# A change to a kernel

A Trainium2 kernel in raw Bass. Each change is traced through the code before it is run; then its result is given, and at the end why.

## The inputs

From the reference program:

~~~python
kernel_name = 'mk_flamingo_gated_d1_seqx_r8_0825c8'
~~~

The reference program's inputs, by name, type and shape:

~~~text
x: float32 [16, 64, 256]
ctx_1024: float32 [16, 64, 128]
g_xattn: float32 [1]
g_ffn: float32 [1]
L0_xattn_Wq: float32 [256, 2048]
L0_xattn_Wk: float32 [128, 2048]
L0_xattn_Wv: float32 [128, 2048]
L0_xattn_Wo: float32 [2048, 256]
L0_xattn_gq: float32 [128]
L0_xattn_gk: float32 [128]
L0_ffn_ln1_w: float32 [256]
L0_ffn_ln2_w: float32 [256]
L0_ffn_wq: float32 [256, 2048]
L0_ffn_wk: float32 [256, 2048]
L0_ffn_wv: float32 [256, 2048]
L0_ffn_wo: float32 [2048, 256]
L0_ffn_gate_w: float32 [16, 256]
L0_ffn_eg_w: float32 [16, 176, 256]
L0_ffn_eu_w: float32 [16, 176, 256]
L0_ffn_ed_w: float32 [16, 256, 176]
L0_ffn_sg_w: float32 [352, 256]
L0_ffn_su_w: float32 [352, 256]
L0_ffn_sd_w: float32 [256, 352]
~~~

## The kernel

This version passes the check below. Parts that the changes do not touch are left out, as marked.

~~~python
from contextlib import ExitStack
import concourse.bass as bass
from concourse import mybir
F32 = mybir.dt.float32
F32R = mybir.dt.float32r
ALU = mybir.AluOpType
ACT = mybir.ActivationFunctionType
AX = mybir.AxisListType.X
P = 128
LN_EXP = "natural_log_exp_and_others"
SEQ = 64
HALVES = 2
class Counter:
    def __init__(self, sem):
        self.sem, self.n = sem, 0
    def mark(self, instruction):
        instruction.then_inc(self.sem, 1)
        self.n += 1
    def link(self, engine, instruction):
        self.mark(instruction)
        engine.wait_ge(self.sem, self.n)
class Unit:
    def __init__(self, plan, kind, half, offset, j=0):
        self.plan, self.kind, self.half, self.offset, self.j = plan, kind, half, offset, j
        self.count = plan.counts[kind]
        self.i = j * 2 + offset
        before = half * self.count + offset
        self.parity = before % 2
# ... lines 29 to 31 left out
        self.last = self.static and self.i == self.count - 1
        self.very_first = self.first and half == 0
# ... lines 34 to 37 left out
    def next(self):
        if not self.last:
            return Unit(self.plan, self.kind, self.half, self.offset + 1, self.j)
        if self.stage_number + 1 < len(self.plan.stages):
            return Unit(self.plan, *self.plan.stages[self.stage_number + 1], 0)
        return None
    def prev(self):
        if not self.first:
            return Unit(self.plan, self.kind, self.half, self.offset - 1, self.j)
        return self.plan.last_of(self.stage_number - 1)
# ... lines 48 to 54 left out
class Pair:
    def __init__(self, plan, kind, half, i):
        self.plan, self.kind, self.half, self.i = plan, kind, half, i
        self.count = plan.counts[kind]
        self.n = half * self.count + i + 1
        self.first, self.last = i == 0, i == self.count - 1
        self.very_first = self.first and half == 0
# ... lines 62 to 65 left out
    def next(self):
        if not self.last:
            return Pair(self.plan, self.kind, self.half, self.i + 1)
        return self.plan.first_of(self.stage_number + 1)
    def prev(self):
        if not self.first:
            return Pair(self.plan, self.kind, self.half, self.i - 1)
        return self.plan.last_of(self.stage_number - 1) if self.stage_number else None
    def of(self, h):
        return 2 * (self.n - 1) + h + 1
class Plan:
    def __init__(self, stages, counts, straight, pieces):
        self.stages, self.counts, self.straight, self.pieces = stages, counts, straight, pieces
    def unit(self, stage_number, i):
        kind, half = self.stages[stage_number]
# ... lines 81 to 85 left out
    def piece(self, u, slot=0):
# ... lines 87 to 102 left out
def plan_of(heads, chunks, shared_chunks):
    pieces = {}
    pairs = heads // 2
    def beside_chunks(half, start, names, step):
        for n, name in enumerate(names.split()):
            if name != "-":
                pieces["m", half, start + n, 0] = (name, step)
    def beside_pairs(kind, half, step, **places):
        for name, (i, slot) in places.items():
            pieces[kind, half, i, slot] = (name, step)
    beside_pairs("a", 0, ("x", 1), stats=(pairs - 5, 1), norm=(pairs - 4, 1), turn=(pairs - 3, 0))
    for kind, half in (("a", 1), ("b", 0)):
        beside_pairs(kind, half, ("y", half != 1), stats=(1, 1), norm=(2, 1), sums=(3, 0), root=(3, 1), scale=(4, 1),
# ... lines 116 to 122 stand in the diff
    stages = [(kind, half) for kind in "abm" for half in range(HALVES)]
    return Plan(stages, {"a": pairs, "b": pairs, "m": chunks}, chunks - shared_chunks - 1, pieces)
def flamingo_layer(nc, x, ctx_t, ctx, head_a, head_b, pair_v, chunk_m, small, out, shared_units):
    TOK, D = x.shape
    H = head_a.shape[0]
    C = ctx_t.shape[0]
    CH = chunk_m.shape[0]
    E = 16
# ... lines 131 to 133 left out
    HT = TOK // HALVES
    NT = HT // P
    KD = D // P
# ... lines 137 to 140 left out
    GROUPS = 2
# ... lines 142 to 147 left out
    PAIR = 2 * P
    MG, MU = 0, D
    M1, M2 = 2 * D, D
    SM_GQ, SM_GK, SM_LN1, SM_LN2, SM_GX, SM_GF, SM_GATE = 0, 1, 2, 4, 6, 7, 8
# ... lines 152 to 154 left out
    SM_W = SM_TIE + E * E
    with ExitStack() as stack:
# ... lines 157 to 160 left out
        def sem(name):
            return stack.enter_context(nc.semaphore(name))
        sm = sb("sm", [P, SM_W])
# ... lines 164 to 168 left out
        xt = sb("xt", [P, KD, HT])
# ... lines 170 to 188 left out
        wk_hi, wk_lo = halves_of("wk", [P, D])
        wo_hi, wo_lo = halves_of("wo", [P, D])
# ... lines 191 to 195 left out
        vs = [sb(f"vs{p}", [P, NT, PAIR]) for p in range(2)]
# ... lines 197 to 205 left out
        pv_hi, pv_lo = sb("pv_hi", [P, 2, HT], F32R), sb("pv_lo", [P, 2, HT], F32R)
# ... lines 207 to 220 left out
        bank_s, bank_t, bank_p = psum("bank_s"), psum("bank_t"), psum("bank_p")
        ld_small, ld_ctx, ld_gates = sem("ld_small"), sem("ld_ctx"), sem("ld_gates")
        ld_ctxt = [sem(f"ld_ctxt{h}") for h in range(HALVES)]
        ld_x = [[sem(f"ld_x{h}_{t}") for t in range(NT)] for h in range(HALVES)]
        ld_a1 = [sem(f"ld_a1_{p}") for p in range(2)]
        ld_a2 = [sem(f"ld_a2_{p}") for p in range(2)]
        ld_b1 = [sem(f"ld_b1_{p}") for p in range(2)]
        ld_b2 = [sem(f"ld_b2_{p}") for p in range(2)]
        ld_v = sem("ld_v")
        ld_m1 = [sem(f"ld_m1_{p}") for p in range(2)]
        ld_m2 = [sem(f"ld_m2_{p}") for p in range(2)]
        st_out = sem("st_out")
        def stage_sems(tag, names):
            return {n: sem(f"{tag}_{n}") for n in names.split()}
        A = stage_sems("a", "wq_hi wq_lo wk_hi wk_lo q_done k_done sq_q sq_k qt kt scores raw scaled max "
                       "sub exp sum inv norm t_done attn_t vo_done vo_hi vo_lo ssk_done ssq_done ln_q "
                       "ln_k r_k r_q pv_done pv_hi pv_lo wo_done")
        B = stage_sems("b", "wq_hi wq_lo wk_hi wk_lo wv_hi wv_lo wo_hi wo_lo q_done k_done v_done qt kt vs scores scaled "
                       "max sub exp sum inv norm t_done attn_t pv_done pv_hi pv_lo wo_done")
        M = stage_sems("m", "wg_hi wg_lo wu_hi wu_lo wd_hi wd_lo g_done u_done silu weighted hh hh_hi hh_lo down")
        dve, act = Counter(sem("dve_step")), Counter(sem("act_step"))
        pe_tr = sem("pe_tr")
        pe_gate = sem("pe_gate")
        pe_cw = sem("pe_cw")
        tok_ready = sem("tok_ready")
        cw_ready = sem("cw_ready")
        var_ready, rough = sem("var_ready"), sem("rough")
        y_ready = sem("y_ready")
        xt_ready, xt_hi_ready, xt_lo_ready = sem("xt_ready"), sem("xt_hi_ready"), sem("xt_lo_ready")
        logits_sub, logits_exp = sem("logits_sub"), sem("logits_exp")
        unit_w_ready = sem("unit_w_ready")
# ... lines 252 to 258 stand in the diff
        def sequence_at(u, t, s):
            if u.kind == "a":
                return t * SPB + s
            return t // 2 * 4 + s * 2 + t % 2
        def by_tile(ap):
            return ap.rearrange("p (h n q) -> p h n q", h=2, q=SEQ)
        def by_row(ap, row):
            return ap.rearrange("p h (b r n) -> p h b r n", r=SPB, n=P)[:, :, :, row, :]
        stages = {"a": A, "b": B, "m": M}
        plan = plan_of(H, CH, SHARED)
        STAGES = plan.stages
        PREP = {(step, half): n for n, (step, half) in enumerate((s_, h_) for s_ in "xyt" for h_ in range(HALVES))}
        piece_at, run_units = plan.piece, plan.run
        def turn_banks(u):
            return (bank_t, bank_p) if u.kind == "a" else (bank_p, bank_s if u.kind == "b" else bank_t)
# ... lines 274 to 279 left out
        def gate_bank(u):
            return (bank_q, bank_v)[u.parity]
        def up_bank(u):
            return (bank_k, bank_s)[u.parity]
        x_v = x.rearrange("(h t p) d -> h p t d", h=HALVES, p=P)
# ... lines 285 to 287 left out
        def _(sp):
# ... lines 289 to 298 left out
            def load_m1(u):
                sp.dma_start(raw_m1[u.parity][:], chunk_m[bass.ds(u.i, 1), :, 0:M1].rearrange("h p n -> p (h n)")).then_inc(ld_m1[u.parity], 16)
            def load_m2(u):
                sp.dma_start(raw_m2[u.parity][:], chunk_m[bass.ds(u.i, 1), :, M1:M1 + M2].rearrange("h p n -> p (h n)")).then_inc(ld_m2[u.parity], 16)
# ... lines 303 to 311 left out
            for h in range(2):
                load_a1(a0, h)
                if not h:
                    sp.dma_start(sm[:], small).then_inc(ld_small, 16)
# ... lines 316 to 319 left out
            def reload_a1(n):
                for h in range(2):
                    sp.wait_ge(A["wq_lo"], numbered("a", n - 1).of(h))
                    sp.wait_ge(A["wk_lo"], numbered("a", n - 1).of(h))
# ... lines 324 to 341 left out
            def reload_b1(n):
                for h in range(2):
                    sp.wait_ge(B["wq_lo"], numbered("b", n - 1).of(h))
                    sp.wait_ge(B["wk_lo"], numbered("b", n - 1).of(h))
                    load_b1(numbered("b", n), h)
            reload_b1(1)
            for n in range(1, HALVES * PAIRS):
                sp.wait_ge(B["wv_lo"], n)
                load_v(numbered("b", n))
                if n + 1 < HALVES * PAIRS:
                    reload_b1(n + 1)
                for h in range(2):
                    sp.wait_ge(B["wo_lo"], numbered("b", n - 1).of(h))
                    load_b2(numbered("b", n), h)
            def refill(half):
                def unit(u):
                    for load, users in ((load_m1, (M["wg_lo"], M["wu_lo"])), (load_m2, (M["wd_lo"],))):
# ... lines 359 to 368 left out
            for half in range(HALVES):
                refill(half)
            for half in range(HALVES):
                for b in range(2):
                    sp.wait_ge(out_ready, 2 * half + b + 1)
                    two = slice(2 * b, 2 * b + 1 if half and b else 2 * b + 2)
                    sp.dma_start(out_v[half, :, two], xs[:, half, two]).then_inc(st_out, 16)
# ... lines 376 to 384 stand in the diff
                        n += 1
                return last
            def tokens_hi(u):
                return lambda k: xt_hi[u.half][:, k, :]
            def tokens_lo(u):
                return lambda k: xt_lo[u.half][:, k, :]
            def await_acc(u, bank):
                if u.stage_number:
                    if u.kind == "m" and u.half:
                        pe.wait_ge(out_ready, bank + 1)
                    else:
                        pe.wait_ge(acc_free, 2 * u.stage_number - 1 + bank)
            def add_output(u, h, w_hi, w_lo, tiles_of=slice(NT)):
                hi, lo = pv_hi[:, h], pv_lo[:, h]
                for t in range(NT)[tiles_of]:
                    tok = slice(t * P, (t + 1) * P)
                    begins = u.first and (u.kind == "m" or not h) and t % 2 == 0
                    if begins:
                        await_acc(u, t // 2)
                    for n, (w, m) in enumerate(((hi, w_hi), (hi, w_lo), (lo, w_hi))):
                        last = nc.tensor.matmul(acc[t // 2][:, (t % 2) * D:(t % 2 + 1) * D], w[:, tok], m,
                                                start=begins and n == 0, stop=True, skip_group_check=True)
                    if u.kind == "m" and u.last and t == 1:
                        last.then_inc(down_part, 1)
                return last
            def output(u, h):
                if u.kind == "a":
                    pe.wait_ge(A["pv_lo"], u.of(1))
                    if u.weighs_values:
                        pe.wait_ge(A["vo_lo"], u.n)
                    add_output(u, h, vo_hi[:, 2 * u.i + h, :], vo_lo[:, 2 * u.i + h, :]).then_inc(A["wo_done"], 1)
                else:
# ... lines 417 to 422 stand in the diff
                    pe.wait_ge(M["hh_lo"], number)
                    last = add_output(u, u.parity, wo_hi[u.parity][:], wo_lo[u.parity][:], tiles_of)
                last.then_inc(M["down"], 1)
            def project_gate(u):
                if u.needs_tokens:
                    pe.wait_ge(xt_lo_ready, KD * u.tokens_number)
                if not u.in_first_pair:
# ... lines 430 to 440 stand in the diff
                    pe.wait_ge(xt_lo_ready, KD * u.tokens_number)
                if u.kind == "b" and h:
                    pe.wait_ge(B["qt"], u.of(0))
                pe.wait_ge(stage["wq_lo"], u.of(h))
                project(query_bank(u, h), wq_hi[h], wq_lo[h], tokens_hi(u), tokens_lo(u)).then_inc(stage["q_done"], 1)
            def project_keys(u, h):
                stage = stages[u.kind]
                pe.wait_ge(stage["wk_lo"], u.of(h))
                if h:
                    pe.wait_ge(stage["kt"], u.of(0))
                if u.kind == "a":
                    if u.needs_tokens and not h:
                        pe.wait_ge(ctxt_lo_ready, u.half + 1)
                    toks = slice(u.half * HT, (u.half + 1) * HT)
                    last = project(bank_k, wk_hi[h], wk_lo[h], lambda k: ctxt_hi[:, toks], lambda k: ctxt_lo[:, toks], 1)
                else:
                    last = project(bank_k, wk_hi[h], wk_lo[h], tokens_hi(u), tokens_lo(u))
                last.then_inc(stage["k_done"], 1)
            def project_values(u, second_tiles):
                pe.wait_ge(B["wv_lo"], u.n)
                if second_tiles:
                    pe.wait_ge(B["vs"], 2 * u.n - 1)
                for b in range(NT // 2):
                    t = b + second_tiles * (NT // 2)
                    n = 0
                    for k in range(KD):
# ... lines 467 to 473 left out
            def value_out(u):
                pe.wait_ge(A["kt"], u.of(1) + 2)
# ... lines 476 to 480 left out
            def norm_q(u):
                pe.wait_ge(A["sq_q"], u.of(1))
                pe.wait_ge(A["qt"], u.of(0))
# ... lines 484 to 489 left out
            def norm_k(u):
                pe.wait_ge(A["sq_k"], u.of(1))
# ... lines 492 to 495 left out
            def scores(u):
                stage = stages[u.kind]
                pe.wait_ge(stage["qt"], u.of(1))
                pe.wait_ge(stage["kt"], u.of(1))
# ... lines 500 to 526 left out
            def head_values(u):
                pe.wait_ge(B["vs"], 2 * u.n)
                pe.wait_ge(B["attn_t"], u.n)
                turned = rows_t[:].rearrange("p n h q -> p (n h q)")
                values = vs[u.n % 2]
                for g in range(G):
                    h, n = divmod(g, NT)
                    cols = slice(g * SEQ, (g + 1) * SEQ)
                    for c in range(P // SEQ):
                        width = slice(h * P + c * SEQ, h * P + (c + 1) * SEQ)
                        for r in range(SPB):
                            rows = slice(r * SEQ, (r + 1) * SEQ)
                            last = nc.tensor.matmul(value_bank(r)[c * SEQ:(c + 1) * SEQ, cols], values[rows, n, width],
                                                    turned[rows, cols], start=True, stop=True)
                last.then_inc(B["pv_done"], 1)
            def turn_tokens(step, banks):
                pe.wait_ge(tok_ready, PREP[step] + 1)
# ... lines 544 to 547 left out
            def prepare(u):
                piece, step = piece_at(u)
                if piece in ("turn", "logits", "spread") and u.kind == "b":
                    pe.wait_ge(B["scaled"], u.n)
                if piece == "turn":
                    turn_tokens(step, turn_banks(u))
                    return [(xt_lo_ready, KD * PREP[step] + k + 1) for k in range(KD)]
                if piece == "logits":
                    pe.wait_ge(xt_ready, step[1] + 1)
                    pe.wait_ge(xt_lo_ready, KD * (PREP[step] + 1))
                    for t in range(NT):
                        for k in range(KD):
                            last = nc.tensor.matmul(turn_banks(u)[1][:, t * E:(t + 1) * E], xt[:, k, t * P:(t + 1) * P],
                                                    sm[:, SM_GATE + k * E:SM_GATE + (k + 1) * E],
                                                    start=k == 0, stop=k == KD - 1)
                    last.then_inc(pe_gate, 1)
                    return [(xt_lo_ready, KD * (PREP[step] + 1)), (logits_sub, step[1] + 1)]
                if piece == "spread":
                    pe.wait_ge(cw_ready, step[1] + 1)
                    for g, bank in enumerate(turn_banks(u)):
                        experts = slice(g * E // GROUPS, (g + 1) * E // GROUPS)
                        for t in range(NT):
                            last = nc.tensor.transpose(bank[:, t * P:(t + 1) * P],
                                                       cw[:, t, experts, :].rearrange("p e n -> p (e n)"), ident)
                    last.then_inc(pe_cw, 1)
                    return [(unit_w_ready, step[1] + 1)]
                return []
            def release(held):
                for semaphore, value in held:
                    pe.wait_ge(semaphore, value)
            def cross_pair(u):
                prev, nxt = u.prev(), u.next()
# ... lines 580 to 584 left out
                if nxt.kind == "a":
                    if prev and prev.weighs_values:
                        pe.wait_ge(A["vo_lo"], prev.n)
# ... lines 588 to 593 left out
                held = prepare(u)
                if nxt.kind == "a":
                    project_queries(nxt, 1)
                if prev:
                    output(prev, 1)
                if nxt.kind == "a":
                    if u.weighs_values:
                        value_out(u)
                    release(held[:1])
                    turn_attn(u)
                    release(held[1:])
                    if not prev:
# ... lines 606 to 614 left out
            def self_pair(u):
                prev, nxt = u.prev(), u.next()
                scores(u)
                if prev.kind == "b":
                    head_values(prev)
                if nxt.kind == "b":
                    project_queries(nxt, 0)
                    project_keys(nxt, 0)
# ... lines 623 to 653 stand in the diff
            pe.wait_ge(ld_small, 16)
            start = plan.first_of(0)
            turn_tokens(("x", 0), (bank_p, bank_t))
            project_keys(start, 0)
            project_keys(start, 1)
            for h in range(2):
                project_queries(start, h)
# ... lines 661 to 665 left out
        def _(act_e):
            def rough_root(step):
                act_e.wait_ge(var_ready, PREP[step] + 1)
                act.link(act_e, nc.scalar.activation(st[:, 1, :], st[:, 0, :], ACT.Ln))
                nc.scalar.activation(st[:, 1, :], st[:, 1, :], ACT.Exp, scale=-0.5).then_inc(rough, 1)
            def mean_squares(source):
                for t in range(NT):
                    act.link(act_e, nc.scalar.activation(junk[:], source[:, t, :], ACT.Square, scale=float(D) ** -0.5,
                                                         accum_out=ms[:, t:t + 1]))
            def root_of_squares():
                act.link(act_e, nc.scalar.activation(st[:, 1, :], ms[:], ACT.Ln, bias=eps6[:, 0:1]))
# ... lines 677 to 684 stand in the diff
                        if kind == "x":
# ... lines 686 to 696 stand in the diff
                    rough_root(step)
                if piece == "root":
                    if u.kind == "m":
                        act_e.preload_act_table_set(LN_EXP)
                    root_of_squares()
                if piece == "sums":
                    if step[0] == "y":
                        act_e.wait_ge(y_ready, step[1] + 1)
                    else:
                        act_e.wait_ge(acc_free, STAGES.index(("b", step[1])) * 2 + 2)
# ... lines 707 to 712 stand in the diff
                if piece == "spread":
                    act_e.wait_ge(pe_cw, step[1] + 1)
                    for g, bank in enumerate(turn_banks(u)):
                        last = nc.scalar.activation(unit_w[step[1]][:, g, :], bank[:], ACT.Copy)
                    last.then_inc(unit_w_ready, 1)
            def square_q(u, h):
                act_e.wait_ge(A["q_done"], u.of(h))
                nc.scalar.activation(sq_q[:, h], query_bank(u, h)[:], ACT.Square, scale=SCALE).then_inc(A["sq_q"], 1)
            def take_k(u, h):
                stage = stages[u.kind]
                act_e.wait_ge(stage["k_done"], u.of(h))
                nc.scalar.activation(kt[:, h], bank_k[:], ACT.Copy).then_inc(stage["kt"], 1)
            def square_k(u, h):
                act_e.wait_ge(A["kt"], u.of(h))
                nc.scalar.activation(sq_k[:, h], kt[:, h], ACT.Square, scale=SCALE).then_inc(A["sq_k"], 1)
            def take_v(u, second_tiles):
# ... lines 729 to 732 left out
                nc.scalar.activation(vs[u.n % 2][:, at:at + NT // 2, :], bank_v[:].rearrange("p (t n) -> p t n", n=PAIR),
                                     ACT.Copy).then_inc(B["vs"], 1)
# ... lines 735 to 740 left out
            def root_q(u):
                act_e.wait_ge(A["ln_q"], u.n)
                nc.scalar.activation(r_q[:], ln_q[:], ACT.Exp, scale=-0.5).then_inc(A["r_q"], 1)
            def root_k(u):
                act_e.wait_ge(A["ln_k"], u.n)
                nc.scalar.activation(r_k[:], ln_k[:], ACT.Exp, scale=-0.5).then_inc(A["r_k"], 1)
# ... lines 747 to 770 left out
            def gate(u):
                act_e.wait_ge(M["g_done"], u.done())
                if not u.very_first:
                    act_e.wait_ge(M["weighted"], u.done(1))
                nc.scalar.activation(gs, gate_bank(u)[:], ACT.Silu).then_inc(M["silu"], 1)
            def split_hidden(u):
                if u.in_first_pair:
                    act_e.wait_ge(B["wo_done"], plan.last_of(u.stage_number - 1).of(u.i))
                else:
                    act_e.wait_ge(M["down"], u.done(2))
                for part, number in u.parts(HT):
                    act_e.wait_ge(M["hh"], number)
                    nc.scalar.activation(pv_hi[:, u.parity, part], hh[:, part], ACT.Copy).then_inc(M["hh_hi"], 1)
            def cross_pair(u):
                prev, nxt = u.prev(), u.next()
# ... lines 786 to 799 left out
                if nxt.kind == "a":
# ... lines 801 to 805 left out
                    prepare(u, 1)
# ... lines 807 to 813 left out
            def self_pair(u):
                nxt = u.next()
                after = nxt.next()
                take_v(u, True)
                if u.prev().kind == "b":
                    take_head_values(u.prev())
                exponentials(u)
                if nxt.kind == "b":
                    take_k(nxt, 0)
                    if after.kind == "m":
                        split_up(after, nxt.of(0))
                prepare(u)
                take_turned(u)
                prepare(u, 1)
                if nxt.kind == "b":
                    take_v(nxt, False)
                    take_k(nxt, 1)
# ... lines 831 to 838 stand in the diff
                else:
                    act_e.wait_ge(M["down"], u.done(2))
                act_e.wait_ge(ld_m2[u.parity], u.loads())
                nc.scalar.activation(wo_hi[u.parity][:], raw_m2[u.parity][:], ACT.Copy).then_inc(M["wd_hi"], 1)
            def split_up(u, used):
                act_e.wait_ge(B["k_done"] if u.in_first_pair else M["u_done"], used)
                act_e.wait_ge(ld_m1[u.parity], u.loads())
                nc.scalar.activation(wk_hi[u.parity][:], raw_m1[u.parity][:, MU:MU + D], ACT.Copy).then_inc(M["wu_hi"], 1)
            def chunk(u):
                nxt = u.next()
                after = nxt.next() if nxt else None
                if nxt:
                    gate(nxt)
                if u.very_first:
# ... lines 853 to 856 left out
                if after:
                    split_up(after, u.done())
                early = piece_at(u)[0] == "root"
                if early:
                    prepare(u)
# ... lines 862 to 889 left out
            act_e.wait_ge(out_ready, 2 * HALVES + 1)
            act_e.dma_start(out_v[HALVES - 1, :, NT - 1], xs[:, HALVES - 1, NT - 1]).then_inc(st_out, 16)
        @block.vector
        def _(v):
# ... lines 894 to 899 left out
            def refined_root():
                link(nc.vector.tensor_tensor(st[:, 3, :], st[:, 0, :], st[:, 1, :], ALU.mult))
                link(nc.vector.tensor_tensor(st[:, 4, :], st[:, 3, :], st[:, 1, :], ALU.mult))
                link(nc.vector.tensor_scalar(st[:, 5, :], st[:, 4, :], -0.5, 1.5, ALU.mult, ALU.add))
                link(nc.vector.tensor_tensor(st[:, 2, :], st[:, 1, :], st[:, 5, :], ALU.mult))
            def per_expert(ap):
# ... lines 906 to 912 stand in the diff
                if piece == "stats":
                    for t in range(NT):
                        if kind == "x":
                            v.wait_ge(ld_x[half][t], 16)
                        dve.mark(nc.vector.bn_stats(bn[:, t, :], xs[:, half, t, :]))
                    v.wait_ge(dve.sem, dve.n)
                    for t in range(NT):
                        dve.mark(nc.vector.bn_aggr(mv[:, t, :], bn[:, t, :]))
                    v.wait_ge(dve.sem, dve.n)
                    nc.vector.tensor_scalar(st[:, 0, :], mv[:, :, 1], 1e-5, None, ALU.add).then_inc(var_ready, 1)
                if piece == "norm":
# ... lines 924 to 926 left out
                    if kind == "x" and PREP[step]:
                        v.wait_ge(pe_tr, KD * PREP[step])
# ... lines 929 to 932 left out
                if piece == "scale":
# ... lines 934 to 936 left out
                    v.wait_ge(pe_tr, KD * PREP[step])
# ... lines 938 to 940 left out
                if piece == "turn":
                    for k, bank in enumerate(turn_banks(u) if u else (bank_p, bank_t)):
                        v.wait_ge(xt_hi_ready, KD * PREP[step] + k + 1)
                        if kind == "x":
                            last = nc.vector.tensor_tensor(xt_lo[half][:, k, :], bank[:], xt_hi[half][:, k, :],
                                                           ALU.subtract)
                        else:
                            col = (SM_LN1 if kind == "y" else SM_LN2) + k
# ... lines 949 to 954 stand in the diff
                    link(nc.vector.tensor_reduce(rmax[:, 0, :], logits, AX, ALU.max))
                    nc.vector.tensor_tensor(rt[:, 0], logits, per_expert(rmax[:, 0, :]), ALU.subtract).then_inc(logits_sub, 1)
                if piece == "equals":
                    v.wait_ge(logits_exp, half + 1)
                    link(nc.vector.tensor_reduce(rmax[:, 1, :], rt[:, 1], AX, ALU.add))
                    link(nc.vector.reciprocal(rmax[:, 2, :], rmax[:, 1, :]))
                    link(nc.vector.tensor_tensor(rt[:, 2], rt[:, 1], per_expert(rmax[:, 2, :]), ALU.mult))
                    link(nc.vector.tensor_tensor(pair1, others, mine, ALU.is_equal))
                if piece == "ties":
                    tie = sm[:, SM_TIE:SM_TIE + E * E].rearrange("p (e f) -> p e f", f=E).unsqueeze(1)
                    link(nc.vector.tensor_tensor(pair1, pair1, tie.to_broadcast([P, NT, E, E]), ALU.mult))
                if piece == "better":
                    link(nc.vector.tensor_tensor(pair2, others, mine, ALU.is_gt))
                if piece == "ranks":
                    link(nc.vector.tensor_tensor(pair1, pair1, pair2, ALU.add))
                if piece == "best":
# ... lines 971 to 973 left out
                if piece == "weights":
# ... lines 975 to 979 left out
                if piece == "blend":
                    link(nc.vector.scalar_tensor_tensor(xs[:, half], ys[:, half], tg[:, 1:2], xs[:, half],
                                                        ALU.mult, ALU.add))
            def split_context_values(u):
                for r in range(SPB):
                    v.wait_ge(A["pv_hi"], u.of(r))
                    nc.vector.tensor_tensor(by_row(pv_lo[:], r), value_bank(r)[:].rearrange("p (h b n) -> p h b n", h=2, n=P),
                                            by_row(pv_hi[:], r), ALU.subtract).then_inc(A["pv_lo"], 1)
            def split_head_values(u):
                for r in range(SPB):
                    v.wait_ge(B["pv_hi"], u.of(r))
                    nc.vector.tensor_tensor(by_sequence(pv_lo[:], r), by_tile(value_bank(r)[:]), by_sequence(pv_hi[:], r),
                                            ALU.subtract).then_inc(B["pv_lo"], 1)
# ... lines 993 to 1023 left out
            def take_q(u, h):
                if u.kind == "a":
                    v.wait_ge(A["sq_q"], u.of(h))
                    nc.vector.tensor_tensor(qt[:, h], query_bank(u, h)[:], gqk[:].to_broadcast([P, HT]), ALU.mult)\
                        .then_inc(A["qt"], 1)
                else:
                    v.wait_ge(B["q_done"], u.of(h))
                    nc.vector.tensor_copy(qt[:, h], query_bank(u, h)[:]).then_inc(B["qt"], 1)
            def split_queries(u, h, user):
                if user:
                    v.wait_ge(stages[user.kind]["q_done"], user.of(h))
# ... lines 1035 to 1040 left out
                else:
                    v.wait_ge(ld_m1[h], 16)
                    nc.vector.tensor_copy(wq_hi[h][:], raw_m1[h][:, MG:MG + D]).then_inc(M["wg_hi"], 1)
            def split_keys(u, h, user):
                if user and u.kind != "m":
                    v.wait_ge(stages[user.kind]["k_done"], user.of(h))
                if u.kind == "a":
                    nc.vector.tensor_copy(wk_hi[h][:, 0:P], raw_a1[h][:, AK:AK + P]).then_inc(A["wk_hi"], 1)
                elif u.kind == "b":
                    nc.vector.tensor_copy(wk_hi[h][:], raw_b1[h][:, D:2 * D]).then_inc(B["wk_hi"], 1)
            def split_gate(u):
                v.wait_ge(M["g_done"], u.done(2))
                v.wait_ge(ld_m1[u.parity], u.loads())
                nc.vector.tensor_copy(wq_hi[u.parity][:], raw_m1[u.parity][:, MG:MG + D]).then_inc(M["wg_hi"], 1)
# ... lines 1055 to 1059 left out
            def split_out(u, h):
                if u.n > 1:
                    v.wait_ge(B["wo_done"], u.of(h) - 2)
                v.wait_ge(ld_b2[h], 16 * u.n)
                nc.vector.tensor_copy(wo_hi[h][:], raw_b2[h][:]).then_inc(B["wo_hi"], 1)
            def split_value_out(u):
                v.wait_ge(A["vo_hi"], u.n)
                two = slice(2 * u.i, 2 * u.i + 2)
                nc.vector.tensor_tensor(vo_lo[:, two, :], bank_k[:].rearrange("p (h n) -> p h n", h=2), vo_hi[:, two, :],
                                        ALU.subtract).then_inc(A["vo_lo"], 1)
            def weigh_gate(u):
                if u.needs_tokens:
                    v.wait_ge(unit_w_ready, u.half + 1)
                if u.static and u.i >= CH - SHARED:
                    weights = ones[:].to_broadcast([P, HT])
                else:
                    weights = unit_w[u.half][:, u.offset % GROUPS, :]
                v.wait_ge(M["silu"], u.done())
                nc.vector.tensor_tensor(gu, gs, weights, ALU.mult).then_inc(M["weighted"], 1)
            def multiply_up(u):
                v.wait_ge(M["weighted"], u.done())
                v.wait_ge(M["u_done"], u.done())
                if not u.very_first:
                    v.wait_ge(M["hh_hi"], u.done(1))
                for part, _ in u.parts(HT):
                    nc.vector.tensor_tensor(hh[:, part], up_bank(u)[:, part], gu[:, part], ALU.mult).then_inc(M["hh"], 1)
            def split_hidden(u):
                for part, number in u.parts(HT):
                    v.wait_ge(M["hh_hi"], number)
                    nc.vector.tensor_tensor(pv_lo[:, u.parity, part], hh[:, part], pv_hi[:, u.parity, part], ALU.subtract)\
# ... lines 1090 to 1098 stand in the diff
                        v.wait_ge(down_part, half + 1)
                    if kind == "m" and b == 1:
                        v.wait_ge(M["down"], last.done())
                    if kind == "b":
                        nc.vector.tensor_tensor(ys[:, half, two], part, ys[:, half, two], ALU.add).then_inc(acc_free, 1)
                        continue
                    gate = tg[:, 0:1] if kind == "a" else tg[:, 1:2]
                    singly = kind == "m" and half == HALVES - 1 and b == 1
                    for own in ((slice(0, 1), slice(1, 2)) if singly else (slice(0, 2),)):
                        into = xs[:, half, two][:, own]
                        nc.vector.scalar_tensor_tensor(into, part[:, own], gate, into, ALU.mult, ALU.add)\
# ... lines 1110 to 1112 left out
            def cross_pair(u):
                prev, nxt = u.prev(), u.next()
                after = nxt.next()
                scale_scores(u)
                if prev:
                    split_context_values(prev)
# ... lines 1119 to 1137 left out
                prepare_piece(*piece_at(u, 1), u)
            def self_pair(u):
                prev, nxt = u.prev(), u.next()
                after = nxt.next()
                scale_scores(u)
                subtract_max(u)
                if prev.kind == "b":
                    split_head_values(prev)
# ... lines 1146 to 1150 left out
                if u.first:
                    read_acc(prev)
                early = piece_at(u)[0] in ("turn", "logits")
                if early:
                    prepare_piece(*piece_at(u), u)
                if nxt.kind == "b":
                    split_queries(after, 0, nxt)
                    split_keys(after, 0, nxt)
                for h in range(2):
                    split_out(u, h)
                if not early:
# ... lines 1162 to 1171 stand in the diff
                prepare_piece(*piece_at(u, 1), u)
                if nxt.kind == "b":
                    split_keys(after, 1, nxt)
# ... lines 1175 to 1181 stand in the diff
                    read_acc(u.prev())
                if nxt:
                    weigh_gate(nxt)
                    multiply_up(nxt)
                with_scalar = piece_at(u)[0] in ("turn", "logits", "spread")
                if not with_scalar:
                    prepare_piece(*piece_at(u), u)
# ... lines 1189 to 1195 stand in the diff
            start = plan.first_of(0)
            split_queries(start, 0, None)
            split_keys(start, 0, None)
            prepare_piece("norm", ("x", 0))
            split_queries(start, 1, None)
            split_keys(start, 1, None)
            v.wait_ge(ld_small, 16)
            v.wait_ge(setup_pool, SETUP)
            nc.vector.scalar_tensor_tensor(gqk[:], sm[:, SM_GQ:SM_GQ + 1], SCALE, sm[:, SM_GK:SM_GK + 1],
# ... lines 1205 to 1209 left out
            prepare_piece("turn", ("x", 0))
            for h in range(2):
                take_q(start, h)
            for h in range(2):
                split_queries(start.next(), h, start)
                split_keys(start.next(), h, start)
# ... lines 1216 to 1219 left out
        def _(pool):
            def rest(lo, raw, hi, signal):
                nc.gpsimd.tensor_tensor(lo, raw, hi, ALU.subtract).then_inc(signal, 1)
            def split_queries(u, h):
                if u.kind == "a":
                    pool.wait_ge(A["wq_hi"], u.of(h))
                    rest(wq_lo[h][:], raw_a1[h][:, AQ:AQ + D], wq_hi[h][:], A["wq_lo"])
                else:
                    pool.wait_ge(B["wq_hi"], u.of(h))
                    rest(wq_lo[h][:], raw_b1[h][:, 0:D], wq_hi[h][:], B["wq_lo"])
            def split_keys(u, h):
                if u.kind == "a":
                    pool.wait_ge(A["wk_hi"], u.of(h))
                    rest(wk_lo[h][:, 0:P], raw_a1[h][:, AK:AK + P], wk_hi[h][:, 0:P], A["wk_lo"])
                else:
                    pool.wait_ge(B["wk_hi"], u.of(h))
                    rest(wk_lo[h][:], raw_b1[h][:, D:2 * D], wk_hi[h][:], B["wk_lo"])
            def split_gate_and_up(u):
                pool.wait_ge(M["wg_hi"], u.done())
                rest(wq_lo[u.parity][:], raw_m1[u.parity][:, MG:MG + D], wq_hi[u.parity][:], M["wg_lo"])
                pool.wait_ge(M["wu_hi"], u.done())
                rest(wk_lo[u.parity][:], raw_m1[u.parity][:, MU:MU + D], wk_hi[u.parity][:], M["wu_lo"])
            def split_down(u):
                pool.wait_ge(M["wd_hi"], u.done())
# ... lines 1244 to 1253 left out
            def split_out(u, h):
                pool.wait_ge(B["wo_hi"], u.of(h))
                rest(wo_lo[h][:], raw_b2[h][:], wo_hi[h][:], B["wo_lo"])
            def cross_pair(u):
                nxt = u.next()
                after = nxt.next()
# ... lines 1260 to 1263 left out
                if u.very_first:
                    pool.wait_ge(ctxt_hi_ready, HALVES)
                    rest(ctxt_lo[:, HT:TOK], ctxt[:, HT:TOK], ctxt_hi[:, HT:TOK], ctxt_lo_ready)
            def self_pair(u):
                nxt = u.next()
                after = nxt.next()
# ... lines 1270 to 1276 left out
            def chunk(u):
                nxt = u.next()
                after = nxt.next() if nxt else None
# ... lines 1280 to 1299 left out
def lay_out(i, np):
# ... lines 1301 to 1303 left out
    D = x.shape[1]
# ... lines 1305 to 1319 left out
    E, I, _ = a["L0_ffn_eg_w"].shape
# ... lines 1321 to 1325 left out
    gate = in_chunks(a["L0_ffn_eg_w"], a["L0_ffn_sg_w"])
# ... lines 1327 to 1351 left out
~~~

## The check

Each version is built for the chip and then run in the instruction-level simulator with its race detector on. The run must end, and the outputs must be finite and agree with the reference within bounds. A version can fail by a data race, a semaphore race, a deadlock, NaN or inf, wrong values, a read of memory that it has not written, or a refusal by the build. The simulator fills memory that was never written with NaN and refuses most reads of bytes that still belong to an earlier tile.

## Change 1, to the kernel above

~~~diff
--- before.py
+++ after.py
@@ -116,7 +116,7 @@
                      turn=(5, 0))
     beside_pairs("b", 1, ("t", 0), sums=(0, 1), root=(1, 0), scale=(1, 1), turn=(2, 0), logits=(3, 0), equals=(3, 1),
                  ties=(4, 0), better=(4, 1), ranks=(5, 0), best=(5, 1), weights=(6, 0), spread=(pairs - 1, 0))
-    experts = "sums root scale turn - logits equals ties better ranks best - weights spread"
+    experts = "sums root scale turn copy logits equals ties better ranks best - weights spread"
     beside_chunks(0, chunks - 16, experts, ("t", 1))
     beside_chunks(0, chunks - 2, "blend", ("t", 0))
     beside_chunks(1, chunks - shared_chunks - 1, "blend", ("t", 1))
@@ -252,7 +252,7 @@
         acc_free = sem("acc_free")
         setup_pool, setup_dve, setup_act = sem("setup_pool"), sem("setup_dve"), sem("setup_act")
         ctxt_hi_ready, ctxt_lo_ready = sem("ctxt_hi_ready"), sem("ctxt_lo_ready")
-        down_part = sem("down_part")
+        down_part, wo_part = sem("down_part"), sem("wo_part")
         out_ready = sem("out_ready")
         def groups(ap):
             return ap.rearrange("p (g k) -> p g k", k=SEQ)
@@ -376,9 +376,10 @@
             sp.wait_ge(st_out, 16 * (2 * HALVES + 1))
         @block.tensor
         def _(pe):
-            def project(bank, w_hi, w_lo, m_hi, m_lo, chunks=KD):
-                n = 0
-                for k in range(chunks):
+            def project(bank, w_hi, w_lo, m_hi, m_lo, chunks=KD, ks=None):
+                ks = ks or range(chunks)
+                n = 3 * ks[0]
+                for k in ks:
                     cols = slice(k * P, (k + 1) * P)
                     for w, m in ((w_hi, m_hi), (w_hi, m_lo), (w_lo, m_hi)):
                         last = nc.tensor.matmul(bank[:], w[:, cols], m(k), start=n == 0, stop=n == 3 * chunks - 1)
@@ -417,6 +418,12 @@
                     pe.wait_ge(B["pv_lo"], u.of(1))
                     pe.wait_ge(B["wo_lo"], u.of(h))
                     add_output(u, h, wo_hi[h][:], wo_lo[h][:]).then_inc(B["wo_done"], 1)
+            def last_outputs(u):
+                pe.wait_ge(B["pv_lo"], u.of(1))
+                pe.wait_ge(B["wo_lo"], u.of(1))
+                add_output(u, 0, wo_hi[0][:], wo_lo[0][:]).then_inc(B["wo_done"], 1)
+                add_output(u, 1, wo_hi[1][:], wo_lo[1][:], slice(0, NT // 2)).then_inc(wo_part, 1)
+                add_output(u, 1, wo_hi[1][:], wo_lo[1][:], slice(NT // 2, NT)).then_inc(B["wo_done"], 1)
             def output_chunk(u):
                 pe.wait_ge(M["wd_lo"], u.done())
                 for tiles_of, number in u.parts(NT):
@@ -430,11 +437,13 @@
                     pe.wait_ge(M["silu"], u.done(2))
                 pe.wait_ge(M["wg_lo"], u.done())
                 project(gate_bank(u), wq_hi[u.parity], wq_lo[u.parity], tokens_hi(u), tokens_lo(u)).then_inc(M["g_done"], 1)
-            def project_up(u):
+            def project_up(u, ks=range(KD)):
                 if not u.in_first_pair:
                     pe.wait_ge(M["hh"], u.done(2))
                 pe.wait_ge(M["wu_lo"], u.done())
-                project(up_bank(u), wk_hi[u.parity], wk_lo[u.parity], tokens_hi(u), tokens_lo(u)).then_inc(M["u_done"], 1)
+                last = project(up_bank(u), wk_hi[u.parity], wk_lo[u.parity], tokens_hi(u), tokens_lo(u), ks=ks)
+                if ks[-1] == KD - 1:
+                    last.then_inc(M["u_done"], 1)
             def project_queries(u, h):
                 stage = stages[u.kind]
                 if u.needs_tokens and not h:
@@ -623,31 +632,38 @@
                 else:
                     project_gate(nxt)
                     project_up(nxt)
-                for h in range(2):
-                    output(prev, h)
-                held = prepare(u)
+                    prepare(u)
+                output(prev, 0)
+                if nxt.kind == "b":
+                    output(prev, 1)
+                    held = prepare(u)
                 turn_attn(u)
                 if nxt.kind == "b":
                     project_queries(nxt, 1)
                     project_values(nxt, False)
                     project_keys(nxt, 1)
                     project_values(nxt, True)
-                release(held)
+                    release(held)
+                else:
+                    output(prev, 1)
+                    pe.wait_ge(unit_w_ready, 1)
+                    head_values(u)
             def chunk(u):
                 prev, nxt = u.prev(), u.next()
-                if u.very_first:
-                    pe.wait_ge(B["vs"], 2 * prev.n)
                 if nxt:
                     project_gate(nxt)
                 if u.very_first:
-                    head_values(prev)
-                if nxt:
+                    project_up(nxt, range(1))
+                    last_outputs(prev)
+                    project_up(nxt, range(1, KD))
+                elif nxt:
                     project_up(nxt)
-                if u.very_first:
-                    for h in range(2):
-                        output(prev, h)
-                prepare(u)
+                late = piece_at(u)[0] == "turn"
+                if not late:
+                    prepare(u)
                 output_chunk(u)
+                if late:
+                    prepare(u)
             pe.wait_ge(setup_pool, SETUP)
             for _ in range(WARM_UP):
                 nc.tensor.matmul(bank_s[:], zeros[:, 0:P], zeros[:], start=True, stop=True)
@@ -677,8 +693,6 @@
                 nc.scalar.activation(st[:, 1, :], st[:, 1, :], ACT.Exp, scale=-0.5).then_inc(rough, 1)
             def take_tokens(step, banks):
                 kind, half = step
-                if kind == "t" and half:
-                    act_e.wait_ge(pe_gate, half)
                 for k, bank in enumerate(banks):
                     act_e.wait_ge(pe_tr, KD * PREP[step] + k + 1)
                     def take(target):
@@ -686,11 +700,17 @@
                             return nc.scalar.activation(target[:, k, :], bank[:], ACT.Copy)
                         col = (SM_LN1 if kind == "y" else SM_LN2) + k
                         return nc.scalar.activation(target[:, k, :], bank[:], ACT.Identity, scale=sm[:, col:col + 1])
-                    if kind == "t":
+                    if kind == "t" and not half:
                         last = take(xt)
                     take(xt_hi[half]).then_inc(xt_hi_ready, 1)
-                if kind == "t":
+                if kind == "t" and not half:
                     last.then_inc(xt_ready, 1)
+            def copy_tokens(step, banks):
+                act_e.wait_ge(pe_gate, step[1])
+                act_e.wait_ge(xt_lo_ready, KD * (PREP[step] + 1))
+                for k, bank in enumerate(banks):
+                    last = nc.scalar.activation(xt[:, k, :], bank[:], ACT.Identity, scale=sm[:, SM_LN2 + k:SM_LN2 + k + 1])
+                last.then_inc(xt_ready, 1)
             def prepare(u, slot=0):
                 piece, step = piece_at(u, slot)
                 if piece == "norm":
@@ -707,6 +727,8 @@
                     mean_squares(ys[:, step[1]])
                 if piece == "turn":
                     take_tokens(step, turn_banks(u))
+                if piece == "copy":
+                    copy_tokens(step, turn_banks(u))
                 if piece == "logits":
                     act_e.wait_ge(logits_sub, step[1] + 1)
                     nc.scalar.activation(rt[:, 1], rt[:, 0], ACT.Exp).then_inc(logits_exp, 1)
@@ -831,8 +853,8 @@
                     if after.kind == "m":
                         split_up(after.next(), nxt.of(1))
                 if not u.deferred:
+                    gate(nxt)
                     take_head_values(u)
-                    gate(nxt)
             def split_down(u):
                 if u.in_first_pair:
                     act_e.wait_ge(B["wo_done"], plan.last_of(u.stage_number - 1).of(u.i))
@@ -906,7 +928,7 @@
                 return ap.unsqueeze(2).to_broadcast([P, NT, E])
             mine = rt[:, 2].unsqueeze(3).to_broadcast([P, NT, E, E])
             others = rt[:, 2].unsqueeze(2).to_broadcast([P, NT, E, E])
-            def prepare_piece(piece, step, u=None):
+            def prepare_piece(piece, step, u=None, between=None):
                 if not piece:
                     return
                 kind, half = step
@@ -949,6 +971,8 @@
                             last = nc.vector.scalar_tensor_tensor(xt_lo[half][:, k, :], bank[:], sm[:, col:col + 1],
                                                                   xt_hi[half][:, k, :], ALU.mult, ALU.subtract)
                         last.then_inc(xt_lo_ready, 1)
+                        if between and not k:
+                            between()
                 if piece == "logits":
                     v.wait_ge(pe_gate, half + 1)
                     logits = turn_banks(u)[1][:, 0:NT * E].rearrange("p (t e) -> p t e", e=E)
@@ -1090,9 +1114,12 @@
                         .then_inc(M["hh_lo"], 1)
             def read_acc(last):
                 kind, half = last.kind, last.half
-                if kind != "m":
-                    v.wait_ge(stages[kind]["wo_done"], last.of(1))
+                by_bank = kind == "b" and half == HALVES - 1
                 for b in range(2):
+                    if by_bank and b == 0:
+                        v.wait_ge(wo_part, 1)
+                    elif kind != "m":
+                        v.wait_ge(stages[kind]["wo_done"], last.of(1))
                     two = slice(2 * b, 2 * b + 2)
                     part = acc[b][:].rearrange("p (t d) -> p t d", d=D)
                     if kind == "m" and b == 0:
@@ -1162,10 +1189,11 @@
                     prepare_piece(*piece_at(u), u)
                 if nxt.kind == "b":
                     take_q(nxt, 1)
+                if nxt.kind == "m":
+                    weigh_gate(nxt)
                 if not u.deferred:
                     split_head_values(u)
                 if nxt.kind == "m":
-                    weigh_gate(nxt)
                     multiply_up(nxt)
                 if nxt.kind == "b":
                     split_queries(after, 1, nxt)
@@ -1175,7 +1203,8 @@
             def chunk(u):
                 nxt = u.next()
                 after = nxt.next() if nxt else None
-                if after:
+                turned_by_scalar = piece_at(u)[0] == "turn"
+                if after and piece_at(u.prev())[0] != "turn":
                     split_gate(after)
                 if u.very_first:
                     split_hidden(u)
@@ -1189,7 +1218,7 @@
                 if nxt:
                     split_hidden(nxt)
                 if with_scalar:
-                    prepare_piece(*piece_at(u), u)
+                    prepare_piece(*piece_at(u), u, between=(lambda: split_gate(after.next())) if turned_by_scalar else None)
                 if u.last:
                     read_acc(u)
             prepare_piece("stats", ("x", 0))
~~~

### Trace

1. Hunks in diff order.
- `experts`: "-" at place 4 becomes "copy".
- New semaphore `wo_part`.
- `project` gains `ks`.
- New PE `last_outputs`.
- `project_up` gains `ks`.
- PE `self_pair` and `chunk` reordered: `prepare(u)`, outputs and `head_values` move (bank_p, bank_s, value banks, acc).
- ACT `take_tokens` writes `xt` only for half 0; new `copy_tokens` writes it for half 1 (`pe_gate`, `xt_lo_ready`, `xt_ready`).
- ACT `self_pair`: `gate(nxt)` before `take_head_values(u)`.
- DVE `prepare_piece` gains `between`; `read_acc` waits by bank; `weigh_gate` earlier; `split_gate` moved around the turn.

2. Sizes. One acc bank holds two slices of D, and bank transposes fill NT*P columns. This fits D=256, KD=2, HT=512, NT=4. `PREP` gives t0=4 and t1=5.

3. Copy piece. The turn sits at chunks-13, the copy at chunks-12, the logits at chunks-11. Does ACT overwrite `xt` while PE still reads half 0? `act_e.wait_ge(pe_gate, step[1])` waits for 1, the half-0 logits. Does ACT read the turn banks while DVE does? `xt_lo_ready` >= 2*6=12 comes after both DVE reads. PE logits then wait for `xt_ready` >= 2 before writing bank_t. `xt_ready` rises once per half, so the counts match. The copies are Scalar reads of PSUM and writes of SBUF, with the scale read from `sm` in SBUF, which is legal.

4. `project` with `ks`. range(1): n runs 0,1,2, with start at n=0. range(1,2): n starts at 3 and stops at 3*2-1=5. `u_done` rises only when ks[-1]==1, so once. Between the parts, `last_outputs` writes acc, another bank, so no `first_mm` clears the bits of bank_s. Closed.

5. `last_outputs` and `read_acc`. Both `wo_done` increments are still made: h=0, then the second half of h=1. `wo_part` rises once, after tiles 0 and 1 of both heads. DVE reads acc[0] after that and acc[1] after `last.of(1)`, while PE is writing acc[1] in the meantime. Those are separate banks. `begins` is false because u is not first. `wo_lo` >= of(1) covers h=0 too, as the Pool increments in order. The first chunk's `pv_hi[:, 0]` rewrite waits for `wo_done` of(0), after the h=0 output. Closed.

6. `split_gate` movement. With the turn at chunk c, chunk c splits c+2 at its start, and `between` splits c+3; chunk c+1 skips it because its previous piece is "turn". c+3 waits for `g_done` of c+1, issued by PE at the start of chunk c. Its load needs the splits of c+1, made earlier. Each chunk is split once and in order. PE's late turn comes after `output_chunk(c)`, whose hidden split was finished by DVE before. No cycle appears.

7. The last self pair u, index 7 if pairs is 8, with nxt the first chunk. The new PE order is `scores(u)`, `head_values(prev)`, `project_gate(nxt)`, `project_up(nxt)`, `prepare(u)`, `output(prev, 0)`, `turn_attn(u)`, `output(prev, 1)`, the `unit_w_ready` wait, `head_values(u)`. Formerly `prepare(u)` followed both outputs, whose `pe.wait_ge(B["pv_lo"], u.of(1))` proves that DVE has read the value banks. That wait no longer precedes the spread. Do the spread's banks overlap the value banks?

8. For kind b, `turn_banks` returns (bank_p, bank_s). `value_bank` is in left-out lines, but the passing code narrows it. In the old first chunk, `project_gate(nxt)` wrote bank_v (parity 1), then `head_values(prev)`, then at once `project_up(nxt)` wrote bank_s. A value bank of v would destroy the gate, and one of s would be overwritten unread. Chunk 0's own gate and up sit in bank_q and bank_k, with no wait for their reads before `head_values`. The acc banks hold running sums. Eight banks less acc, q, k, v, s leave bank_p and bank_t, and each `value_bank(r)` is written over all G*SEQ=512 columns, so the two rows r take both. Thus the spread writes bank_p, which holds the previous pair's values.

9. Is there another order? `prepare(u)` for "spread" waits for `B["scaled"]` >= u.n and `cw_ready` >= 1. DVE runs `scale_scores(u)` first, then `subtract_max(u)`, and only then `split_head_values(prev)`, so "scaled" comes before the value-bank read. `cw_ready` belongs to the "weights" piece at pair 6, ahead of pair 7's spread. Its exact increment is left out, but the piece runs in an earlier pair. `project_gate` waits for `xt_lo_ready` 10 and `wg_lo`; `project_up` for `wu_lo`. Their hi parts come from DVE `split_queries(after, 0, nxt)` and ACT `split_up(after, nxt.of(0))` in pair 6. The Pool could not put these behind `split_out(u, h)`: that needs `wo_done` of prev, which PE reaches only after those projections. None of these waits proves the reads of `head_values(prev)` finished.

10. The readers. ACT `take_head_values(prev)` copies the value banks to `pv_hi` after `pv_done`, and DVE `split_head_values(prev)` subtracts `value_bank(r)[:]` after `pv_hi`. PE meanwhile may pass twelve matmuls and transpose `cw` into bank_p over all four quadrants. The Trainium skill's PSUM page says TensorE writing and VectorE or ScalarE reading one bank and quadrant at once is a collision, and that PSUM must be guarded by bank and quadrant. The projections take time, but they are no wait. The accesses stand unordered.

11. The rest of the boundary. `head_values(u)` follows `unit_w_ready` 1, so ACT's reads of bank_p and bank_s are over before their reuse. The removed `B["vs"]` wait is repeated in `head_values(u)` at 2*u.n. ACT's gate before `take_head_values(u)` needs only `g_done`, issued earlier. DVE `weigh_gate` gets silu and `unit_w_ready` before it waits for `pv_hi`. No deadlock is seen.

12. Weighing. The copy, bank-wise acc read and gate move close. The spread into bank_p ahead of the `pv_lo` wait is left open; it rests on a deduced bank map. If the schedule let PE run ahead, values would also be wrong, but the missing order itself should be reported first. The forecast is a data race on bank_p.

Verdict before the run: it fails with a data race (chance of passing: 22 in 100).

### Result

The version failed with a data race.

~~~text
PsumBankConflict: PSUM bank conflict (core 0): Activation READ(bank_p) and the earlier PE WRITE(bank_p) both use PSUM bank 7, partitions 0-31, and nothing orders them: the earlier instruction is PE instruction #3408 and engine Activation is only synchronized with PE instructions through #3392.
Prior Instruction I-4498 :  PE Matmult out=[dt.float32@bank_p_set+384:[[512, 128], [1, 128]]] in=[dt.float32@sm_set+40:[[488, 128], [1, 128]], dt.float32@cw_set+768:[[1024, 128], [1, 128]]] start_tensor_calc=True stop_tensor_calc=True is_transpose=True tile_size=(128, 128) tile_position=(0, 0) 
Current Instruction I-6230 : ACT Activation wait:S[b_pv_done]>=15 out=[dt.float32r@pv_hi_set:[[1024, 128], [128, 8], [1, 64]]] in=[dt.float32@bank_p_set:[[512, 128], [1, 512]], 0, 1, 0] func=ActivationFunctionType.Copy  update:S[b_pv_hi]++1
~~~

## Trying a fix

Steps 7 to 10 found this: `wait:S[b_pv_done]>=15` marks `take_head_values(prev)` for pair 15, reading bank_p (bank 7). PE #3408 is the transposing write of `cw` in pair 16's spread, beyond the known #3392. The moved `prepare(u)` set it off; it needs `pv_lo` up to `prev.of(1)` before it.

~~~diff
--- before.py
+++ after.py
@@ -633,4 +633,5 @@
                     project_gate(nxt)
                     project_up(nxt)
+                    pe.wait_ge(B["pv_lo"], prev.of(1))
                     prepare(u)
                 output(prev, 0)
~~~

`pv_lo` at 30 follows both subtractions of pair 15, each of which waits for its ACT copy through `pv_hi`, so every reader of the value banks precedes the spread. DVE and ACT reach these reads without the spread, and `output(prev, 0)` makes the same wait next, so no deadlock is added. The remaining risk lies in left-out lines: the earlier gate may share memory with attention data, or ACT may order the late turn differently. Chance of passing: 82 in 100.

The patched version passed the check.

The run confirms that the one added wait orders the spread after the reads of bank_p; the patched version was not run on a chip. It cures the fault: the spread still stands before `output(prev, 0)`, which makes the same wait next. Given up is any overlap of the spread with ScalarE's and VectorE's reads of the previous pair's values. The other moved hunks passed only together. No other place to mend shows.

## Why change 1 failed

A PE write into a PSUM bank must be ordered after every ScalarE or VectorE read of the old contents in the quadrants it writes. Here both engines read them, and no wait proved that the reads were over. Before the change, `pe.wait_ge(B["pv_lo"], u.of(1))` inside `output` gave that proof ahead of `prepare(u)`.

A chip is exposed too: the PSUM skill page makes a PE write beside a ScalarE read of one bank and quadrant a collision with wrong data, and a transpose landing first would replace the values. Not run.

The trace in hindsight. Steps 7 to 10 decided it, and they hold. Step 8 reached bank_p by elimination, because `value_bank` is left out; the message settles that bank_p holds values, while its bank_t half is only likely. Step 9 did not see the `cw_ready` increment, and the message shows no order from it either. The DVE read named in step 10 is not in the message; the same added wait covers it. Step 11's absence of a deadlock agrees with the patched version, which only adds a wait.

To carry over. When a PE block that writes a PSUM bank is moved ahead of another step, list the waits inside that step and check whether one of them was the only proof that the bank's previous contents had been read by each engine that reads them.
